# A change to a kernel

A Trainium2 kernel in Tile for eight cores. Each change is traced through the code before it is run; then its result is given, and at the end why.

## The inputs

From the reference program:

~~~python
kernel_name = 'mk_adj_preln_d2_adj_r2_1d5219'
_drawn_inputs = setup_float32
def setup_float32(seed: int=0):
    np.random.seed(seed)
    _w = jnp.asarray
    def _rec_inputs():
        import jax
        import jax.numpy as jnp
        _gk = jax.random.key(0)
        x = -0.0002928 + 1 * jax.random.normal(jax.random.fold_in(_gk, 1), (2048, 256), jnp.float32)
        _a = jax.random.bernoulli(jax.random.fold_in(_gk, 2), 0.0078125, (2048, 2048))
        _a = jnp.logical_or(_a, jnp.swapaxes(_a, -1, -2))
        _a = jnp.logical_or(_a, jnp.eye(2048, dtype=bool))
        _af = _a.astype(jnp.float32)
        _af = _af * jax.random.uniform(jax.random.fold_in(_gk, 3), (2048, 2048), jnp.float32, 0.05, 1000000000.0)
        adj = _af
        return (x, adj)
    x, adj = _rec_inputs()
    def _L0_gnn_setup():
        import jax, jax.numpy as jnp
        import numpy as np
        N_HEADS = 4
        N_HIDDEN = 256
        SLOPE = 0.01
        NEG = -1000000000.0
        key = jax.random.key(0)
        k1, k2, k3, k4 = jax.random.split(key, 4)
        N, F_IN = (4096, 256)
        h = jax.random.normal(k1, (N, F_IN), dtype=jnp.float32)
        W = jax.random.normal(k2, (F_IN, N_HIDDEN * N_HEADS), dtype=jnp.float32) * 0.05
        a = jax.random.normal(k3, (N_HEADS, 2 * N_HIDDEN, 1), dtype=jnp.float32) * 0.05
        adj_mat = jnp.where(jax.random.uniform(k4, (N, N)) < 0.01, 0.0, NEG).astype(jnp.float32)
        return {'h': h, 'adj_mat': adj_mat, 'W': W, 'a': a}
    _L0_gnn_all = _L0_gnn_setup()
    _L0_gnn_in = {k: v for k, v in _L0_gnn_all.items() if k in ('W', 'a')}
    del _L0_gnn_all
    def _L1_gnn_setup():
        import jax, jax.numpy as jnp
        import numpy as np
        N = 4096
        F_IN = 256
        F_OUT = 256
        DENSITY = 0.01
        key = jax.random.key(0)
        k_x, k_adj, k_w, k_b = jax.random.split(key, 4)
        input_features = jax.random.normal(k_x, (N, F_IN), dtype=jnp.float32)
        adj = (jax.random.uniform(k_adj, (N, N)) < DENSITY).astype(jnp.float32)
        idx = jnp.arange(N)
        adj = adj.at[idx, idx].set(1.0)
        W = jax.random.normal(k_w, (F_IN, F_OUT), dtype=jnp.float32) / np.sqrt(F_IN)
        b = jax.random.normal(k_b, (F_OUT,), dtype=jnp.float32) * 0.01
        return {'input_features': input_features, 'adj': adj, 'W': W, 'b': b}
    _L1_gnn_all = _L1_gnn_setup()
    _L1_gnn_in = {k: v for k, v in _L1_gnn_all.items() if k in ('W', 'b')}
    del _L1_gnn_all
    return {'x': x, 'adj': adj, 'L0_gnn_W': _L0_gnn_in['W'], 'L0_gnn_a': _L0_gnn_in['a'], 'L1_gnn_W': _L1_gnn_in['W'], 'L1_gnn_b': _L1_gnn_in['b']}
def setup_float32(seed=0):
    import zlib
    import numpy as np
    out = dict(_drawn_inputs(seed))
    spreads = {}
    factors = {'L1_gnn_b': 6.897}
    for name, (base, spread) in spreads.items():
        noise = np.random.default_rng([zlib.crc32(name.encode()), seed]).standard_normal(out[name].shape)
        drawn = base * np.exp(spread * noise) if base else spread * noise
        out[name] = jnp.asarray(drawn.astype(out[name].dtype))
    for name, factor in factors.items():
        out[name] = (out[name] * factor).astype(out[name].dtype)
    return out
def setup_inputs():
    return {k: jnp.asarray(v).astype(jnp.bfloat16) for k, v in setup_float32(0).items()}
~~~

## The kernel

This version passes the check below. Lines that stand in the diff are not repeated here, as marked.

~~~python
import concourse.bass as bass
import concourse.tile as tile
from concourse import mybir
from concourse.libnrt import PhysicalAddress
from concourse.replica_groups import get_dma_mask_from_physical, logical_to_physical_core_id
BF = mybir.dt.bfloat16
F16 = mybir.dt.float16
F32 = mybir.dt.float32
I32 = mybir.dt.int32
ALU = mybir.AluOpType
ACT = mybir.ActivationFunctionType
AX = mybir.AxisListType
GROUPS = [list(range(8))]
N = 2048
F = 256
# ... lines 16 to 26 stand in the diff
def rank_route(arm, src_rank, dst_rank):
    base = arm.logical - arm.logical % 8
    node = arm.node_id_4
    src = PhysicalAddress.from_phys(logical_to_physical_core_id(base + src_rank, node))
    dst = PhysicalAddress.from_phys(logical_to_physical_core_id(base + dst_rank, node))
    return dst.pnc, dst.rid, get_dma_mask_from_physical(src.phys, dst.phys)
def kernel(tc, ins, outs):
    nc = tc.nc
    x, adj, W, a = ins["x"], ins["adj"], ins["L0_gnn_W"], ins["L0_gnn_a"]
    W1, b1 = ins["L1_gnn_W"], ins["L1_gnn_b"]
    out = outs[0]
# ... lines 38 to 45 stand in the diff
        nc.sync.dma_start(out=a16[:], in_=a[:, :, :].flatten().rearrange("(r p) -> r p", p=128))
        Wt = sb.tile([128, 2, H * F], BF, name="Wt")
        for ft in range(2):
            nc.sync.dma_start(out=Wt[:, ft, :], in_=W[ft * 128 : (ft + 1) * 128, :])
        adjall = sb.tile([128, 2, N], BF, name="adjall")
        adjt = [[adjall[:, t, c * 1024 : (c + 1) * 1024] for c in range(2)] for t in range(2)]
        adjr = adj[:, :].rearrange("(p t) j -> p t j", t=2)
        for t, lo, hi in ((0, 0, 1024), (0, 1024, 2048), (1, 0, 1024), (1, 1024, 1536), (1, 1536, 2048)):
            nc.sync.dma_start(out=adjall[:, t, lo:hi], in_=adjr[:, t, lo:hi])
        W1t = sb.tile([128, 2, F], BF, name="W1t")
# ... lines 56 to 61 stand in the diff
            return src[t][r // 4][:, s : s + 255 : 2]
        nc.scalar.preload_act_table_set("natural_log_exp_and_others")
        identt = sb.tile([128, 128], BF, name="identt")
        nc.gpsimd.memset(identt[:], 0.0)
        nc.gpsimd.affine_select(
            out=identt[:], in_=identt[:], compare_op=ALU.not_equal, fill=1.0,
            base=0, pattern=[[-1, 128]], channel_multiplier=1,
        )
        ident = identt[:]
        ones = sb.tile([128, 256], BF, name="ones")
        nc.vector.memset(ones[:], 1.0)
        hone = ones[:, 0:1]
        epst = sb.tile([128, 1], F32, name="epst")
        nc.vector.memset(epst[:], 1e-5)
        mine = sb.tile([128, 2, FO], BF, name="mine")
        nc.vector.memset(mine[:, :, F:FO], float(H))
        every2 = [sb.tile([128, 8, F], BF, name=f"res{t}") for t in range(2)]
# ... lines 79 to 85 stand in the diff
            st = wk.tile([128, 6], F32, tag="bnst", name="bnst")
            nc.vector.bn_stats(st[:], s)
            mv = sb.tile([128, 2], F32, name=nm + "mv")
            nc.vector.bn_aggr(mv[:], st[:])
            return mv
        def ln_b(mv, nm):
            lnv = wk.tile([128, 1], F32, tag="lnv", name="lnv")
            nc.scalar.activation(lnv[:], mv[:, 1:2], ACT.Ln, bias=epst[:])
            rstd = sb.tile([128, 1], F32, name=nm + "rstd")
            nc.scalar.activation(rstd[:], lnv[:], ACT.Exp, scale=-0.5)
            return rstd
        def ln_relu_dve(d, s, mv, rstd):
            z = wk.tile([128, F], BF, tag="lnz", name="lnz")
            nc.vector.tensor_scalar(z[:], s, mv[:, 0:1], rstd[:], op0=ALU.subtract, op1=ALU.mult)
            nc.vector.tensor_scalar(d, z[:], 0.0, None, op0=ALU.max)
        def ln_nmr(mv, rstd, nm):
            nmr = sb.tile([128, 1], F32, name=nm + "nmr")
            nc.vector.scalar_tensor_tensor(
                nmr[:], in0=mv[:, 0:1], scalar=-1.0, in1=rstd[:], op0=ALU.mult, op1=ALU.mult
            )
            return nmr
        def ln_relu_act(d, s, rstd, nmr):
            nc.scalar.activation(d, s, ACT.Relu, bias=nmr[:], scale=rstd[:])
        amx = {}
        def amax_half(t, c):
            m = wk.tile([128, 512], BF, tag=f"mx{c}", name="mx")
            nc.vector.tensor_tensor(m[:], adjt[t][c][:, 0:512], adjt[t][c][:, 512:1024], op=ALU.max)
            amx[t, c] = m
        def amax_more(t, lo):
            m = amx[t, 0]
            nc.vector.tensor_tensor(m[:], m[:], adjt[t][1][:, lo : lo + 512], op=ALU.max)
        diag = sb.tile([128, 2, 128], BF, name="diag")
        def amax_comb(t):
            m = amx[t, 0]
            nc.vector.tensor_tensor(m[:], m[:], amx[t, 1][:], op=ALU.max)
        def amax_fold(t, w_):
            m = amx[t, 0]
            nc.vector.tensor_tensor(m[:, 0:w_], m[:, 0:w_], m[:, w_ : 2 * w_], op=ALU.max)
        am = sb.tile([128, 2], F32, name="am")
        def amax_max(t, w_):
            nc.vector.tensor_reduce(
                am[:, t : t + 1], amx[t, 0][:, 0:w_], axis=AX.X, op=ALU.max, negate=True
            )
        def amax_diag(t):
            nc.gpsimd.tensor_scalar(diag[:, t, :], ident, am[:, t : t + 1], 1.0, op0=ALU.mult, op1=ALU.mult)
        def true_max_attention(sl):
            ds = bass.ds
            one = lambda nm, shape, dt=BF: sb.tile(shape, dt, name="tm_" + nm)
            Vs = one("Vs", [128, H, 8])
            v32 = V32[:].rearrange("p t h s -> p h s t")
            vview = Vs[:].rearrange("p h (l s t) -> p h l s t", l=2, s=2)
            nc.vector.tensor_copy(vview[:, :, 0], v32)
            nc.vector.tensor_tensor(vview[:, :, 1], v32, vview[:, :, 0], op=ALU.subtract)
            zero = one("zero", [128, 128])
            nc.vector.memset(zero[:], 0.0)
            hTa = one("hTa", [128, 2, 16, 128])
            hr = one("hr", [128, F])
            hTt = one("hTt", [128, 2, 128])
            at = one("at", [128, 16, 128])
            vh = one("vh", [128, 8])
            si = one("si", [128, 1], F32)
            hq = one("hq", [128, 2, 128])
            z = one("z", [128, 16, 128], F32)
            mx = one("mx", [128, 1], F32)
            zs = one("zs", [128, 1], F32)
            E = one("E", [128, 16, 128])
            Er = one("Er", [128, 128])
            ET = one("ET", [128, 128])
            o = one("o", [128, F])
            oT = one("oT", [128, 2, 128])
# ... lines 156 to 163 stand in the diff
            def close(k):
                nc.tensor.matmul(sl[k], lhsT=zero[:], rhs=zero[:], start=False, stop=True)
            def turn(k, src):
                nc.tensor.matmul(sl[k], lhsT=src, rhs=ident, start=True, stop=True)
            with tc.For_i(0, NT, 1) as q:
                nc.vector.tensor_copy(hr[:], hall[:, ds(q, 1), 0:F].rearrange("p o f -> p (o f)"))
                for ft in range(2):
                    turn(ft, hr[:, ft * 128 : (ft + 1) * 128])
                    nc.vector.tensor_copy(hTa[:, ft, ds(q, 1), :].rearrange("f o p -> f (o p)"), sl[ft])
# ... lines 173 to 180 stand in the diff
                    nc.vector.tensor_copy(wc[:], Wt[:, :, ds(h * F, F)])
                    for k in range(4):
                        c = k // 2 * 4 + k % 2
                        nc.tensor.matmul(
                            sl[0][:, 0:1], lhsT=hTt[:, k % 2, :], rhs=vh[:, c : c + 1], start=k == 0, stop=k == 3
                        )
                    nc.vector.tensor_copy(si[:], sl[0][:, 0:1])
                    with tc.For_i(0, NT, 1) as q:
                        nc.vector.tensor_copy(hq[:], hTa[:, :, ds(q, 1), :].rearrange("f k o p -> f k (o p)"))
                        for k in range(4):
                            c = k // 2 * 4 + 2 + k % 2
                            nc.tensor.matmul(
                                sl[0], lhsT=vh[:, c : c + 1].to_broadcast([128, 128]), rhs=hq[:, k % 2],
                                start=k == 0, stop=k == 3,
                            )
                        nc.vector.tensor_scalar(
                            z[:, ds(q, 1), :].rearrange("i o p -> i (o p)"), sl[0], si[:], None, op0=ALU.add
                        )
                    nc.vector.scalar_tensor_tensor(zf, in0=zf, scalar=0.01, in1=zf, op0=ALU.mult, op1=ALU.max)
                    nc.vector.tensor_tensor(z[:], z[:], at[:], op=ALU.add)
                    nc.vector.tensor_reduce(mx[:], zf, axis=AX.X, op=ALU.max, negate=True)
                    nc.scalar.activation(E[:].rearrange("i q p -> i (q p)"), zf, ACT.Exp, bias=mx[:], accum_out=zs[:])
                    nc.vector.tensor_scalar(zs[:], zs[:], float(H), None, op0=ALU.mult)
                    nc.vector.reciprocal(zs[:], zs[:])
                    init(1)
                    init(2)
                    with tc.For_i(0, NT, 1) as q:
                        nc.vector.tensor_copy(Er[:], E[:, ds(q, 1), :].rearrange("i o p -> i (o p)"))
                        nc.vector.tensor_copy(hr[:], hall[:, ds(q, 1), 0:F].rearrange("p o f -> p (o f)"))
                        turn(0, Er[:])
                        nc.vector.tensor_copy(ET[:], sl[0])
                        for k in range(2):
                            nc.tensor.matmul(
                                sl[1 + k], lhsT=ET[:], rhs=hr[:, k * 128 : (k + 1) * 128], start=False, stop=False
                            )
                    for k in range(2):
                        close(1 + k)
                        nc.vector.tensor_scalar(o[:, k * 128 : (k + 1) * 128], sl[1 + k], zs[:], None, op0=ALU.mult)
                    for k in range(2):
                        turn(3 * k, o[:, k * 128 : (k + 1) * 128])
                        nc.vector.tensor_copy(oT[:, k], sl[3 * k])
                    for c in range(2):
                        cs = slice(c * 128, (c + 1) * 128)
                        for k in range(2):
                            nc.tensor.matmul(sl[1 + c], lhsT=oT[:, k], rhs=wc[:, k, cs], start=k == 0, stop=k == 1)
                        acc_ = xa[:, ds(t, 1), cs].rearrange("i o f -> i (o f)")
                        nc.vector.tensor_tensor(acc_, acc_, sl[1 + c], op=ALU.add)
            nc.vector.tensor_copy(xt[:], xa[:])
            nc.vector.memset(Wt[:], 0.0)
        sched = tc.manual_schedule(
            engines={
                mybir.EngineType.PE, mybir.EngineType.Activation, mybir.EngineType.DVE, mybir.EngineType.Pool
            }
        )
        sched.__enter__()
        warmup(14)
        mv0 = ln_a(xt[:, 0, :], "l00")
        rs0 = ln_b(mv0, "l00")
# ... lines 239 to 245 stand in the diff
        z0 = [wk.tile([128, F], BF, tag="lnz", name="lnz") for t in range(2)]
        for t, (mv, rs) in enumerate(((mv0, rs0), (mv1, rs1))):
            nc.vector.tensor_scalar(z0[t][:], xt[:, t, :], mv[:, 0:1], rs[:], op0=ALU.subtract, op1=ALU.mult)
        for t in range(2):
            nc.vector.tensor_scalar(mine[:, t, 0:F], z0[t][:], 0.0, None, op0=ALU.max)
# ... lines 251 to 258 stand in the diff
            eng_copy(WT[ft][:, half * 4 : half * 4 + 4, :], p[:])
        w_trans(0, 0, nc.scalar.copy)
        w_trans(0, 1, nc.vector.tensor_copy)
        w_trans(1, 0, nc.scalar.copy)
        for t in range(2):
            for dt in range(2):
                nc.tensor.transpose(
# ... lines 266 to 280 stand in the diff
            nc.tensor.matmul(
                p[:], lhsT=ones[:, 0:128], rhs=diag[:, t : t + 1, :].to_broadcast([128, 4, 128]),
# ... lines 283 to 289 stand in the diff
                    nc.tensor.matmul(
                        pv[:, ft, h * 2 : h * 2 + 2], lhsT=WT[ft][:, h * 2 + dt, :], rhs=aTv[:, h, dt, :],
                        start=dt == 0, stop=dt == 1,
                    )
        amax_half(0, 0)
        g_trans(0, 0)
        vmm(0, range(H))
        vmm(1, (0, 1))
        g_trans(0, 1)
        vmm(1, (2, 3))
        amax_half(0, 1)
        V = sb.tile([128, 2, H, 2], BF, name="V")
        nc.scalar.copy(V[:].rearrange("p t h s -> p t (h s)"), pv[:])
        amax_comb(0)
        ssq = sb.tile([128, 1], BF, name="ssq")
        vsq = wk.tile([128, 16], F32, tag="vsq", name="vsq")
        with nc.allow_low_precision(reason="compared with a bound that has slack"):
# ... lines 307 to 313 stand in the diff
            for ft in range(2):
                nc.tensor.matmul(
                    pd[:, t, :], lhsT=hT[:, ft, t * 128 : (t + 1) * 128], rhs=V[:, ft, :, 1],
                    start=ft == 0, stop=ft == 1,
                )
        pq = bank([128, 1])
        nc.tensor.matmul(pq[:], lhsT=ones[:, 0:128], rhs=ssq[:], start=True, stop=True)
        amax_half(1, 0)
# ... lines 322 to 346 stand in the diff
        for hp in range(2):
            p = bank([128, 2, F])
            pS.append(p)
            for h2 in range(2):
                for ft in range(2):
                    h = hp * 2 + h2
                    nc.tensor.matmul(
                        p[:, h2, :], lhsT=V[:, ft, h, 0:1].to_broadcast([128, 128]), rhs=hT[:, ft, :],
                        start=ft == 0, stop=ft == 1,
# ... lines 356 to 454 stand in the diff
        rz = sb.tile([128, 2, H], F32, name="rz")
        Y = [sb.tile([128, H, F], BF, name=f"Y{t}") for t in range(2)]
# ... lines 457 to 468 stand in the diff
            pY[t, hp] = p
            for h2 in range(2):
                for ft in range(2):
                    nc.tensor.transpose(p[:, h2, ft, :], Y[t][:, hp * 2 + h2, ft * 128 : (ft + 1) * 128], ident)
        def ycopy(t, hp, act):
            dst = YT[t][:, hp * 2 : hp * 2 + 2]
            if act:
                nc.scalar.copy(dst, pY[t, hp][:])
            else:
                nc.vector.tensor_copy(dst, pY[t, hp][:])
        def resid(t):
            px[t] = bank([128, F], nm="px")
            nc.tensor.matmul(px[t][:], lhsT=ident, rhs=xt[:, t, :], start=True, stop=False)
        def proj(t, hp):
            for h in (2 * hp, 2 * hp + 1):
                for ft in range(2):
                    nc.tensor.matmul(
                        px[t][:], lhsT=YT[t][:, h, ft, :], rhs=Wt[:, ft, h * F : (h + 1) * F],
                        start=False, stop=h == H - 1 and ft == 1,
                    )
        mvs = {}
        def layer_norm(t, between=lambda: None):
            st = wk.tile([128, 6], F32, tag="bnst", name="bnst")
            nc.vector.bn_stats(st[:], px[t][:])
            between()
            mv = sb.tile([128, 2], F32, name=f"l1{t}mv")
            nc.vector.bn_aggr(mv[:], st[:])
            zp = wk.tile([128, F], F32, tag="zp", name="zp")
            nc.vector.tensor_scalar(zp[:], px[t][:], mv[:, 0:1], 0.0, op0=ALU.subtract, op1=ALU.max)
            mvs[t] = mv, zp
        def layer_out(cc, t):
            mv, zp = mvs[t]
            rs = ln_b(mv, f"l1{t}")
            nc.vector.tensor_scalar(h1[t][:], zp[:], rs[:], None, op0=ALU.mult)
            return cc.remote_dma_broadcast_einops(
# ... lines 504 to 520 stand in the diff
            dst = AT[:, jp * 2 : jp * 2 + 2, :]
            if act:
# ... lines 523 to 575 stand in the diff
            for jp in range(2, 8):
                a_trans(jp, jp % 2 == 0)
            for t, inc in ((0, inc0), (1, inc1)):
                cc.wait_inc(cc.sems[t], inc, acquire=[every1[t][:]])
            cc.wait_inc(cc.sems[2], incc, acquire=[cntr[:]])
        for w_ in (512, 256, 128):
            nc.vector.tensor_tensor(acc[:, :, 0:w_], acc[:, :, 0:w_], acc[:, :, w_ : 2 * w_], op=ALU.add)
        nc.vector.tensor_reduce(rows[:], acc[:, :, 0:128], axis=AX.X, op=ALU.add)
        deg = sb.tile([128, 2], F32, name="deg")
        nc.vector.tensor_reduce(deg[:], cntr[:].rearrange("p r t -> p t r"), axis=AX.X, op=ALU.add)
        rdeg = sb.tile([128, 2], F32, name="rdeg")
        nc.vector.reciprocal(rdeg[:], deg[:])
        Z = [bank([128, 2, 128], nm="Z") for t in range(2)]
        def z_part(tj, t, fts=(0, 1)):
            for ft in fts:
                for r in range(8):
                    nc.tensor.matmul(
                        Z[t][:, ft, :], lhsT=every1[tj][:, r, ft * 128 : (ft + 1) * 128],
                        rhs=AT[:, 2 * r + tj, t * 128 : (t + 1) * 128],
                        start=tj == 0 and r == 0 and ft == 0, stop=tj == 1 and r == 7 and ft == 1,
                    )
        z_part(0, 0)
        z_part(0, 1, (0,))
        z_part(1, 0)
        z_part(0, 1, (1,))
        ratio = sb.tile([128, 2], F32, name="ratio")
        nc.vector.tensor_tensor(ratio[:], rows[:], rdeg[:], op=ALU.mult)
        def x1b(t):
            nc.vector.scalar_tensor_tensor(
                x1[:, t, :], in0=b1t[:], scalar=ratio[:, t : t + 1], in1=x1[:, t, :], op0=ALU.mult, op1=ALU.add
            )
        x1b(0)
        with tc.collective(replica_groups=GROUPS, shared_outs=[e[:] for e in every2], sems=2, stream="g2") as cc:
            for t in range(2):
                Zb = sb.tile([128, 2, 128], BF, name=f"Zb{t}")
                nc.scalar.copy(Zb[:, 0, :], Z[t][:, 0, :])
                nc.vector.tensor_copy(Zb[:, 1, :], Z[t][:, 1, :])
                pz = bank([128, F])
                for ft in range(2):
                    nc.tensor.matmul(pz[:], lhsT=Zb[:, ft, :], rhs=W1t[:, ft, :], start=ft == 0, stop=ft == 1)
                nc.vector.scalar_tensor_tensor(
                    every2[t][:, 0, :], in0=pz[:], scalar=rdeg[:, t : t + 1], in1=x1[:, t, :],
                    op0=ALU.mult, op1=ALU.add,
                )
                if t == 0:
                    z_part(1, 1)
                    x1b(1)
            for arm in tc.SwitchCoreId([mybir.EngineType.Pool], n=128):
                rank = arm.logical % 8
                if rank:
                    pid, rid, mask = rank_route(arm, rank, 0)
                    for t in range(2):
                        cc.remote_dma(
                            every2[t][:, rank, :], every2[t][:, 0, :], remote_sem=cc.sems[t],
                            pid=pid, routing_id=rid, dma_engine_mask=mask,
                        )
                else:
                    cc.wait_entry_barrier(synchronizes=[])
                    total = sum(bin(rank_route(arm, r, 0)[2]).count("1") for r in range(1, 8))
                    for t in range(2):
                        cc.wait_inc(cc.sems[t], total, acquire=[every2[t][:]])
        sched.__exit__(None, None, None)
        outr = out[:, :].rearrange("(r p t) f -> p r t f", r=8, t=2)
        for t in range(2):
            nc.sync.dma_start(out=outr[:, :, t, :], in_=every2[t][:])
~~~

## The check

Each version is built for the chip and then run in the instruction-level simulator with its race detector on. The run must end, and the outputs must be finite and agree with the reference within bounds. A version can fail by a data race, a semaphore race, a deadlock, NaN or inf, wrong values, a read of memory that it has not written, or a refusal by the build. The simulator fills memory that was never written with NaN and refuses most reads of bytes that still belong to an earlier tile. Tile gives a tile its slot at its first write; tiles of one tag take their slots in the order in which the code first writes them, while other ready work may be reordered; a deadlock over slots is found when the kernel is built.

## Change 1, to the kernel above

~~~diff
--- before.py
+++ after.py
@@ -16,11 +16,12 @@
 H = 4
 NT = 16
 FO = F + 1
-VSQ_SAFE = (60.0 / 16.2) ** 2
-PROD = (
-    "uB0 uB1 uA0 uA1 pA0 uB2 pA1 uB3 uB4 pC0 uA2 pA2 uB5 pC1 uB6 uA3 pA3 uA4 pC2 pA4 pC3".split()
-)
-CONS = "B0 A0 B1 A1 B2 C0 B3 A2 B4 C1 B5 A3 B6 C2 A4 C3".split()
+VSQ_SAFE = (43.0 / 16.2) ** 2
+KINDS = "AABAABBABCCBBCBAAABBBABBBAABAAAA"
+ORDER = (
+    "u0 u2 u1 u3 u5 p0 p1 u4 p3 u6 p4 u8 u7 u11 p7 p9 u12 p10 u14 u15 u16 p15 u18 p13 u17 p16 u19 p17 u20 u22"
+    " E u21 u23 p21 Y u24 M0 u25 M1 u27 M2 u26 p25 M3 p26 u28 u29 p28 u30 p29 u31 p30 p31"
+).split()
 def input_shard_spec():
     core = ("core_a", "core_b", "hbm")
     return {"x": (core, None), "adj": (core, None)}
@@ -38,8 +39,8 @@
     with tc.sbuf_pool(name="sb", bufs=1) as sb, tc.psum_pool(name="ps", bufs=1) as ps, tc.sbuf_pool(
         name="wk", bufs=4
     ) as wk:
-        def bank(shape, dt=F32, nm="pw"):
-            return ps.tile(shape, dt, tag="b", bufs=8, name=nm)
+        def bank(shape, dt=F32, nm="pw", tag="x"):
+            return ps.tile(shape, dt, tag=tag, bufs=4, name=nm)
         xt = sb.tile([128, 2, F], BF, name="xt")
         nc.sync.dma_start(out=xt[:], in_=x[:, :].rearrange("(p t) f -> p t f", t=2))
         a16 = sb.tile([16, 128], BF, name="a16")
@@ -56,6 +57,8 @@
         nc.sync.dma_start(out=W1t[:], in_=W1[:, :].rearrange("(t p) f -> p t f", p=128))
         b1t = sb.tile([128, F], BF, name="b1t")
         nc.sync.dma_start(out=b1t[:], in_=b1[:].unsqueeze(0).to_broadcast([128, F]))
+        def j_tile(k):
+            return 2 * (k % 8) + k // 8
         def adj_block(src, t, jt):
             r = jt // 2
             s = (r % 4) * 256 + jt % 2
@@ -79,7 +82,7 @@
         for t in range(2):
             nc.gpsimd.memset(every2[t][:], 0.0)
         def warmup(n):
-            w_ = bank([128, 256], nm="warm")
+            w_ = bank([128, 256], nm="warm", tag="y")
             for _ in range(n):
                 nc.tensor.matmul(w_[:], lhsT=ones[:, 0:128], rhs=ones[:], start=True, stop=True)
         def ln_a(s, nm):
@@ -108,7 +111,7 @@
             nc.scalar.activation(d, s, ACT.Relu, bias=nmr[:], scale=rstd[:])
         amx = {}
         def amax_half(t, c):
-            m = wk.tile([128, 512], BF, tag=f"mx{c}", name="mx")
+            m = wk.tile([128, 512], BF, tag=f"mx{c}", bufs=2, name="mx")
             nc.vector.tensor_tensor(m[:], adjt[t][c][:, 0:512], adjt[t][c][:, 512:1024], op=ALU.max)
             amx[t, c] = m
         def amax_more(t, lo):
@@ -138,7 +141,7 @@
             nc.vector.tensor_tensor(vview[:, :, 1], v32, vview[:, :, 0], op=ALU.subtract)
             zero = one("zero", [128, 128])
             nc.vector.memset(zero[:], 0.0)
-            hTa = one("hTa", [128, 2, 16, 128])
+            hTa = AT[:].rearrange("p (k q) i -> p k (q i)", k=2).rearrange("p k (q i) -> p k q i", i=128)
             hr = one("hr", [128, F])
             hTt = one("hTt", [128, 2, 128])
             at = one("at", [128, 16, 128])
@@ -156,8 +159,10 @@
             wc = one("wc", [128, 2, F])
             xa = one("xa", [128, 2, F], F32)
             nc.vector.tensor_copy(xa[:], xt[:])
-            hall = every[:].rearrange("p r (t f) -> p (r t) f", t=2)
-            adjv = adjall[:].rearrange("i t (r p u) -> i t r u p", r=8, u=2)
+            hall = one("hall", [128, NT, F])
+            for u in range(2):
+                nc.vector.tensor_copy(hall[:, u * 8 : u * 8 + 8, :], every[0][u][:, :, 0:F])
+            adjv = adjall[:].rearrange("i t (r p u) -> i t u r p", r=8, u=2)
             zf = z[:].rearrange("i q p -> i (q p)")
             def init(k):
                 nc.tensor.matmul(sl[k], lhsT=zero[:], rhs=zero[:], start=True, stop=False)
@@ -173,8 +178,8 @@
             with tc.For_i(0, 2, 1) as t:
                 nc.vector.tensor_copy(hTt[:], hT[:, :, ds(t * 128, 128)])
                 nc.vector.tensor_copy(
-                    at[:].rearrange("i (r u) p -> i r u p", u=2),
-                    adjv[:, ds(t, 1)].rearrange("i o r u p -> i (o r) u p"),
+                    at[:].rearrange("i (u r) p -> i u r p", u=2),
+                    adjv[:, ds(t, 1)].rearrange("i o u r p -> i (o u) r p"),
                 )
                 with tc.For_i(0, H, 1) as h:
                     nc.vector.tensor_copy(vh[:], Vs[:, ds(h, 1), :].rearrange("p o f -> p (o f)"))
@@ -239,7 +244,7 @@
         mv1 = ln_a(xt[:, 1, :], "l01")
         rs1 = ln_b(mv1, "l01")
         aT = sb.tile([128, 16], BF, name="aT")
-        pa = bank([128, 16], BF)
+        pa = bank([128, 16], BF, tag="y")
         nc.tensor.transpose(pa[:], a16[:], ident[0:16, 0:16])
         nc.vector.tensor_copy(aT[:], pa[:])
         aTv = aT[:].rearrange("p (h s t) -> p h t s", h=H, s=2, t=2)
@@ -251,8 +256,8 @@
         WT = [sb.tile([128, 8, 128], BF, name=f"WT{ft}") for ft in range(2)]
         hT = sb.tile([128, 2, F], BF, name="hT")
         pT = bank([128, 2, F], BF)
-        def w_trans(ft, half, eng_copy):
-            p = bank([128, 4, 128], BF)
+        def w_trans(ft, half, eng_copy, tag="x"):
+            p = bank([128, 4, 128], BF, tag=tag)
             for c in range(4):
                 lo = (half * 4 + c) * 128
                 nc.tensor.transpose(p[:, c, :], Wt[:, ft, lo : lo + 128], ident)
@@ -266,15 +271,16 @@
                     pT[:, dt, t * 128 : (t + 1) * 128], mine[:, t, dt * 128 : (dt + 1) * 128], ident
                 )
         nc.vector.tensor_copy(hT[:], pT[:])
-        w_trans(1, 1, nc.scalar.copy)
+        w_trans(1, 1, nc.scalar.copy, "y")
         GT = sb.tile([128, NT, 2, 128], BF, name="GT")
+        AT = sb.tile([128, NT, F], BF, name="AT")
         pG = {}
-        def g_trans(t, q):
-            p = bank([128, 4, 128], nm="pG")
+        def g_trans(t, q, tag="y"):
+            p = bank([128, 4, 128], nm="pG", tag=tag)
             pG[t, q] = p
             for k in range(4):
                 nc.tensor.matmul(
-                    p[:, k, :], lhsT=adj_block(adjt, t, q * 4 + k), rhs=ident, start=k == 0, stop=False
+                    p[:, k, :], lhsT=adj_block(adjt, t, j_tile(q * 4 + k)), rhs=ident, start=k == 0, stop=False
                 )
         def g_exp(t, q):
             p = pG[t, q]
@@ -283,7 +289,7 @@
                 start=False, stop=True,
             )
             nc.scalar.activation(GT[:, q * 4 : q * 4 + 4, t, :], p[:], ACT.Exp)
-        pv = bank([128, 2, 2 * H])
+        pv = bank([128, 2, 2 * H], tag="y")
         def vmm(ft, heads):
             for h in heads:
                 for dt in range(2):
@@ -307,7 +313,7 @@
             nc.scalar.activation(vsq[:], pv[:].rearrange("p t c -> p (t c)"), ACT.Square, accum_out=ssq[:])
         V32 = sb.tile([128, 2, H, 2], F32, name="V32")
         nc.scalar.copy(V32[:].rearrange("p t h s -> p t (h s)"), pv[:])
-        gate = sb.tile([128, 3], F32, name="gate")
+        gate = sb.tile([128, 2], F32, name="gate")
         flag = sb.tile([1, 1], I32, name="flag")
         pd = bank([128, 2, H])
         for t in range(2):
@@ -322,27 +328,40 @@
         dmine = sb.tile([128, 2, H], F32, name="dmine")
         nc.vector.tensor_scalar(gate[:, 0:1], pq[:], VSQ_SAFE, None, op0=ALU.is_le)
         nc.vector.tensor_scalar(gate[:, 1:2], pq[:], VSQ_SAFE, -0.99, op0=ALU.is_le, op1=ALU.mult)
-        nc.gpsimd.tensor_scalar(gate[:, 2:3], gate[:, 0:1], 0.01, 1.0, op0=ALU.mult, op1=ALU.mult)
         amax_fold(0, 256)
         amax_more(1, 0)
         amax_fold(0, 128)
         nc.scalar.copy(dmine[:], pd[:])
+        vmine = sb.tile([128, 2, H], F32, name="vmine")
+        nc.scalar.activation(vmine[:], pd[:], ACT.Exp, scale=gate[:, 0:1])
         dall = sb.tile([128, 8, 8], F32, name="dall")
-        every = sb.tile([128, 8, 2 * FO], BF, name="every")
-        with tc.collective(
-            replica_groups=GROUPS, shared_outs=[dall[:], every[:]], sems=2, stream="gh"
-        ) as cc:
-            incs = [
-                cc.remote_dma_broadcast_einops(o_, i_, remote_sem=cc.sems[k], repeat="R p f -> S p R f")
-                for k, (o_, i_) in enumerate((
-                    (dall[:], dmine[:].rearrange("p t h -> p (t h)")),
-                    (every[:], mine[:].rearrange("p t f -> p (t f)")),
-                ))
-            ]
-            cc.wait_inc(cc.sems[0], incs[0], acquire=[dall[:]])
-            cc.wait_inc(cc.sems[1], incs[1], acquire=[every[:]])
+        hv = [[sb.tile([128, FO], BF, name=f"hv{h}{t}") for t in range(2)] for h in range(H)]
+        every = [[sb.tile([128, 8, FO], BF, name=f"ev{h}{t}") for t in range(2)] for h in range(H)]
+        cch = tc.collective(
+            replica_groups=GROUPS, shared_outs=[dall[:]] + [e[:] for eh in every for e in eh], sems=9, stream="gh"
+        )
+        cc = cch.__enter__()
+        arrivals, waited = [], []
+        def arrived():
+            for sem, inc, dst in arrivals[len(waited) :]:
+                waited.append(dst)
+                cc.wait_inc(sem, inc, acquire=[dst])
+        def share(dst, src):
+            k = len(arrivals)
+            inc = cc.remote_dma_broadcast_einops(dst, src, remote_sem=cc.sems[k], repeat="R p f -> S p R f")
+            arrivals.append((cc.sems[k], inc, dst))
+            if k == 0:
+                arrived()
+        def share_h(h, t):
+            nc.gpsimd.tensor_scalar(
+                hv[h][t][:], mine[:, t, :], vmine[:, t, h : h + 1], 1.0, op0=ALU.mult, op1=ALU.mult
+            )
+            share(every[h][t][:], hv[h][t][:])
+        share(dall[:], dmine[:].rearrange("p t h -> p (t h)"))
+        share_h(0, 0)
+        share_h(1, 0)
         C = sb.tile([128, H, F], BF, name="C")
-        S99 = sb.tile([128, H, F], F32, name="S99")
+        S99 = sb.tile([128, 2, F], F32, name="S99")
         pS = []
         for hp in range(2):
             p = bank([128, 2, F])
@@ -356,99 +375,73 @@
                     )
         g_trans(0, 2)
         g_trans(0, 3)
-        g_trans(1, 0)
-        g_trans(1, 1)
+        g_trans(1, 0, "x")
+        g_trans(1, 1, "x")
         amax_max(0, 128)
         amax_diag(0)
+        share_h(0, 1)
+        share_h(1, 1)
         amax_more(1, 512)
         amax_max(1, 512)
         amax_diag(1)
-        v = sb.tile([128, NT, H], F32, name="v")
-        w = sb.tile([128, NT, H], F32, name="w")
+        r = sb.tile([128, NT, H], F32, name="r")
         nd = sb.tile([128, NT, H], F32, name="nd")
         dv = dall[:].rearrange("p r (t h) -> p (r t) h", t=2)
-        for hp in range(2):
-            nc.scalar.activation(C[:, hp * 2 : hp * 2 + 2, :], pS[hp][:], ACT.Exp, scale=gate[:, 1:2])
-            if hp == 0:
-                nc.scalar.activation(v[:], dv, ACT.Exp, scale=gate[:, 0:1])
-                nc.scalar.activation(w[:], dv, ACT.Exp, scale=gate[:, 2:3])
-        g_exp(0, 0)
-        g_exp(0, 1)
-        g_exp(1, 0)
-        g_exp(1, 1)
-        for q in (2, 3):
-            g_trans(1, q)
-            g_exp(0, q)
-            g_exp(1, q)
-        nc.scalar.activation(S99[:], C[:], ACT.Ln)
-        dg = sb.tile([128, NT, H], F32, name="dg")
-        nc.gpsimd.tensor_scalar(dg[:], dv, gate[:, 0:1], 1.0, op0=ALU.mult, op1=ALU.mult)
+        nc.scalar.activation(C[:, 0:2, :], pS[0][:], ACT.Exp, scale=gate[:, 1:2])
+        nc.scalar.activation(r[:], dv, ACT.Exp, scale=gate[:, 1:2])
+        nc.scalar.activation(C[:, 2:4, :], pS[1][:], ACT.Exp, scale=gate[:, 1:2])
         nc.gpsimd.tensor_scalar(nd[:], dv, gate[:, 1:2], 1.0, op0=ALU.mult, op1=ALU.mult)
         nc.gpsimd.tensor_scalar(flag[:], gate[0:1, 0:1], 0.5, None, op0=ALU.is_lt)
-        jt_of = {name: i for i, name in enumerate(CONS)}
         Us, Ps = {}, {}
-        def u_dve(n):
-            jt = jt_of[n]
-            U = wk.tile([128, H, F], BF, tag="U", bufs=5, name="U")
-            for h in range(H):
+        def u_dve(i):
+            h0, jt = i // 16 * 2, j_tile(i % 16)
+            U = wk.tile([128, 2, F], BF, tag="U", bufs=8, name="U")
+            for h in range(2):
                 nc.vector.tensor_scalar(
-                    U[:, h, :], C[:, h, :], w[:, jt, h : h + 1], v[:, jt, h : h + 1], op0=ALU.mult, op1=ALU.max
+                    U[:, h, :], C[:, h0 + h, :], r[:, jt, h0 + h : h0 + h + 1], 1.0, op0=ALU.mult, op1=ALU.max
                 )
-            Us[n] = U
-        def u_act(n):
-            jt = jt_of[n]
-            U = wk.tile([128, H, F], BF, tag="UA", bufs=3, name="UA")
-            for h in range(H):
-                nc.scalar.activation(U[:, h, :], S99[:, h, :], ACT.Relu, bias=nd[:, jt, h : h + 1])
-            for h in range(H):
-                nc.scalar.activation(U[:, h, :], U[:, h, :], ACT.Exp, bias=dg[:, jt, h : h + 1])
-            Us[n] = U
-        def product(n, eng):
-            jt = jt_of[n]
-            P = wk.tile([128, H, F], BF, tag="P", bufs=8, name="P")
-            g = GT[:, jt : jt + 1].rearrange("p k t i -> p k (t i)")
-            eng.tensor_tensor(P[:], Us[n][:], g.to_broadcast([128, H, F]), op=ALU.mult)
-            Ps[n] = P
-        for n in CONS:
-            if n[0] == "C":
-                u_act(n)
-        for op in PROD:
-            n = op[1:]
-            if op[0] == "u":
-                u_dve(n)
+            Us[i] = U
+        def u_act(i):
+            h0, jt = i // 16 * 2, j_tile(i % 16)
+            U = wk.tile([128, 2, F], BF, tag="UA", bufs=3, name="UA")
+            for h in range(2):
+                nc.scalar.activation(
+                    U[:, h, :], S99[:, h, :], ACT.Relu, bias=nd[:, jt, h0 + h : h0 + h + 1]
+                )
+            nc.scalar.activation(U[:], U[:], ACT.Exp)
+            Us[i] = U
+        def product(i, eng):
+            P = wk.tile([128, 2, F], BF, tag="P", bufs=26, name="P")
+            g = GT[:, i % 16 : i % 16 + 1].rearrange("p k t i -> p k (t i)")
+            eng.tensor_tensor(P[:], Us[i][:], g.to_broadcast([128, 2, F]), op=ALU.mult)
+            Ps[i] = P
+        pending = [(2, 0), (3, 0), (2, 1), (3, 1)]
+        def dve_step(tok):
+            i = int(tok[1:])
+            if tok[0] == "M":
+                t, c = i // 2, i % 2
+                nc.vector.tensor_scalar(A[t][c][:], adjt[t][c], 0.0, None, op0=ALU.not_equal)
+                if c == 1:
+                    row_acc(t)
+            elif tok[0] == "p":
+                product(i, nc.vector)
             else:
-                product(n, nc.vector)
-            if n[0] == "B":
-                product(n, nc.gpsimd)
-        O = [[bank([128, 512], nm="O") for h in range(H)] for t in range(2)]
-        def attend(n, t):
-            jt = jt_of[n]
-            hj = every[:, jt // 2, (jt % 2) * FO : (jt % 2 + 1) * FO]
-            for h in range(H):
-                nc.tensor.matmul(
-                    O[t][h][:, 0:FO], lhsT=Ps[n][:, h, t * 128 : (t + 1) * 128], rhs=hj,
-                    start=jt == 0, stop=jt == NT - 1,
-                )
-        for n in CONS[:-3]:
-            for t in range(2):
-                attend(n, t)
-        for n in CONS[-3:]:
-            attend(n, 0)
-        for n in CONS[-3:-1]:
-            attend(n, 1)
+                u_dve(i)
+                if KINDS[i] == "B":
+                    product(i, nc.gpsimd)
+                    if pending:
+                        share_h(*pending.pop(0))
+        O = {}
+        def attend(i, h2, t):
+            h, k = i // 16 * 2 + h2, i % 16
+            nc.tensor.matmul(
+                O[h, t][:, 0:FO], lhsT=Ps[i][:, h2, t * 128 : (t + 1) * 128], rhs=every[h][k // 8][:, k % 8, :],
+                start=k == 0, stop=k == NT - 1,
+            )
         A = [[sb.tile([128, N // 2], BF, name=f"A{t}{c}") for c in range(2)] for t in range(2)]
-        def mask(t, c):
-            nc.vector.tensor_scalar(A[t][c][:], adjt[t][c], 0.0, None, op0=ALU.not_equal)
-        for t, c in ((0, 0), (0, 1), (1, 0)):
-            mask(t, c)
         acc = sb.tile([128, 2, N // 2], BF, name="acc")
         def row_acc(t):
             nc.gpsimd.tensor_tensor(acc[:, t], A[t][0][:], A[t][1][:], op=ALU.add)
-        row_acc(0)
-        unsafe = nc.values_load(
-            flag[:],
-            skip_runtime_bounds_check_because="a comparison wrote it",
-        )
         x1 = sb.tile([128, 2, F], F32, name="x1")
         h1 = [sb.tile([128, F], BF, name=f"h1{t}") for t in range(2)]
         every1 = [sb.tile([128, 8, F], BF, name=f"ev1{t}") for t in range(2)]
@@ -457,12 +450,12 @@
         YT = [sb.tile([128, H, 2, 128], BF, name=f"YT{t}") for t in range(2)]
         px = {}
         def recip(t, h):
-            nc.vector.reciprocal(rz[:, t, h : h + 1], O[t][h][:, F:FO])
+            nc.vector.reciprocal(rz[:, t, h : h + 1], O[h, t][:, F:FO])
         def evac(t, h):
             if h % 2 == 0:
-                nc.vector.tensor_scalar(Y[t][:, h, :], O[t][h][:, 0:F], rz[:, t, h : h + 1], None, op0=ALU.mult)
+                nc.vector.tensor_scalar(Y[t][:, h, :], O[h, t][:, 0:F], rz[:, t, h : h + 1], None, op0=ALU.mult)
             else:
-                nc.scalar.activation(Y[t][:, h, :], O[t][h][:, 0:F], ACT.Copy, scale=rz[:, t, h : h + 1])
+                nc.scalar.activation(Y[t][:, h, :], O[h, t][:, 0:F], ACT.Copy, scale=rz[:, t, h : h + 1])
         pY = {}
         def transp(t, hp):
             p = bank([128, 2, 2, 128], BF)
@@ -503,18 +496,17 @@
             return cc.remote_dma_broadcast_einops(
                 every1[t][:], h1[t][:], remote_sem=cc.sems[t], repeat="R p f -> S p R f"
             )
-        AT = sb.tile([128, NT, F], BF, name="AT")
-        pc = bank([128, 8, 2, 2], nm="pc")
+        pc = []
         def colcnt(half):
             for jp in range(half * 4, half * 4 + 4):
                 for k in range(2):
                     for t in range(2):
                         nc.tensor.matmul(
-                            pc[:, jp, k, t : t + 1], lhsT=adj_block(A, t, jp * 2 + k), rhs=hone,
+                            pc[0][:, jp, k, t : t + 1], lhsT=adj_block(A, t, jp * 2 + k), rhs=hone,
                             start=True, stop=True,
                         )
         def a_trans(jp, act):
-            p = bank([128, 2, 2, 128], BF)
+            p = bank([128, 2, 2, 128], BF, tag="y")
             for k in range(2):
                 for t in range(2):
                     nc.tensor.transpose(p[:, k, t, :], adj_block(A, t, jp * 2 + k), ident)
@@ -523,53 +515,105 @@
                 nc.scalar.copy(dst, p[:].rearrange("p k t i -> p k (t i)"))
             else:
                 nc.vector.tensor_copy(dst, p[:].rearrange("p k t i -> p k (t i)"))
+        for t, q in ((0, 0), (0, 1), (1, 0), (1, 1)):
+            g_exp(t, q)
+        nc.scalar.activation(S99[:], C[:, 0:2, :], ACT.Ln)
+        acts = [i for i, n in enumerate(KINDS) if n == "C"]
+        for q in (2, 3):
+            u_act(acts[q - 2])
+            g_trans(1, q)
+            g_exp(0, q)
+            g_exp(1, q)
+        for i in acts[2:]:
+            u_act(i)
+        cut_ = ORDER.index("E")
+        for tok in ORDER[:cut_]:
+            dve_step(tok)
+        arrived()
+        cch.__exit__(None, None, None)
+        for h in range(2):
+            for t in range(2):
+                O[h, t] = bank([128, 512], nm="O")
+        for i, h2 in ((0, 0), (1, 0), (0, 1), (1, 1)):
+            for t in range(2):
+                attend(i, h2, t)
+        for i in range(2, 16):
+            for h2 in range(2):
+                for t in range(2):
+                    attend(i, h2, t)
+        for t in range(2):
+            for h in range(2, H):
+                O[h, t] = bank([128, 512], nm="O", tag="y")
+        def attends(i, ts=(0, 1)):
+            for h2 in range(2):
+                for t in ts:
+                    attend(i, h2, t)
+        for i in range(16, 20):
+            attends(i)
+        unsafe = nc.values_load(
+            flag[:],
+            skip_runtime_bounds_check_because="a comparison wrote it",
+        )
+        for h in (1, 0):
+            for t in range(2):
+                recip(t, h)
+        for t in range(2):
+            for h in range(2):
+                evac(t, h)
+        with tc.If(unsafe > 0):
+            true_max_attention([O[h, t][:, 384:512] for h in range(2) for t in range(2)])
+        transp(0, 0)
+        transp(1, 0)
+        ycopy(1, 0, True)
+        for tok in ORDER[cut_ + 1 :]:
+            if tok == "Y":
+                ycopy(0, 0, False)
+            else:
+                dve_step(tok)
+        attends(20)
+        attends(21)
+        for t in range(2):
+            resid(t)
+            proj(t, 0)
+        for i in range(22, 26):
+            attends(i)
+        for i in range(26, 32):
+            attends(i, (0,))
+        for i in range(26, 31):
+            attends(i, (1,))
         cnts = sb.tile([128, 8, 2], F32, name="cnts")
         cntr = sb.tile([128, 8, 2], F32, name="cntr")
         rows = sb.tile([128, 2], F32, name="rows")
         with tc.collective(
             replica_groups=GROUPS, shared_outs=[every1[0][:], every1[1][:], cntr[:]], sems=3, stream="g1"
         ) as cc:
-            for h in (1, 0, 3, 2):
+            for h in (3, 2):
                 recip(0, h)
-            for h in (0, 1, 2, 3):
+            for h in (2, 3):
                 evac(0, h)
-            mask(1, 1)
-            row_acc(1)
-            transp(0, 0)
             transp(0, 1)
-            ycopy(0, 0, False)
-            ycopy(0, 1, True)
-            attend(CONS[-1], 1)
-            with tc.If(unsafe > 0):
-                true_max_attention([O[1][h][:, 384:512] for h in range(H)])
-            resid(0)
-            proj(0, 0)
-            for h in (0, 1):
-                recip(1, h)
-            for h in (0, 1):
-                evac(1, h)
-            for h in (2, 3):
+            ycopy(0, 1, False)
+            attends(31, (1,))
+            proj(0, 1)
+            for h in (3, 2):
                 recip(1, h)
             for h in (2, 3):
                 evac(1, h)
-            transp(1, 0)
-            proj(0, 1)
-            ycopy(1, 0, True)
+            pc.append(bank([128, 8, 2, 2], nm="pc", tag="y"))
+            colcnt(0)
             transp(1, 1)
-            resid(1)
-            layer_norm(0, lambda: ycopy(1, 1, False))
-            colcnt(0)
-            proj(1, 0)
+            ycopy(1, 1, True)
+            layer_norm(0)
+            inc0 = layer_out(cc, 0)
+            colcnt(1)
             proj(1, 1)
-            inc0 = layer_out(cc, 0)
             a_trans(0, True)
             layer_norm(1)
             inc1 = layer_out(cc, 1)
             for t in range(2):
                 nc.scalar.copy(x1[:, t, :], px[t][:])
             a_trans(1, False)
-            colcnt(1)
-            nc.vector.tensor_reduce(cnts[:], pc[:], axis=AX.X, op=ALU.add)
+            nc.vector.tensor_reduce(cnts[:], pc[0][:], axis=AX.X, op=ALU.add)
             incc = cc.remote_dma_broadcast_einops(
                 cntr[:], cnts[:], remote_sem=cc.sems[2], rearrange="R p S f -> S p R f"
             )
~~~

### Trace

1. The diff in order.
 - `VSQ_SAFE` goes from 60 to 43. `KINDS`/`ORDER` (32 items of 2 heads) replace `CONS`/`PROD`.
 - `bank`: one tag of 8 becomes tags `x` and `y`, 4 banks each.
 - `j_tile` permutes j tiles. `mx` gets bufs=2.
 - `true_max_attention`: `hTa` becomes a view of `AT`, `hall` a copy, `at` is reordered.
 - `gate` loses column 2. `vmine`, `hv` and eight `every` tiles are new. Collective `gh` gets 9 semaphores and stays open longer.
 - `U`, `UA`, `P` are halved in size, with `P` bufs=26. `S99` covers two heads. `v`, `w`, `dg` give way to `r`.
 - `O` is keyed `[h, t]`, half in each tag. The `If` moves before `g1`. `pc` and `a_trans` use `y`.

2. Algebra. The old item was max(exp(-0.99s)·exp(0.01d), exp(d)). Dividing by exp(d) gives max(C·r, 1) with `r` = exp(-0.99d), and `u_dve` writes `op0=ALU.mult, op1=ALU.max` against 1.0. The missing exp(d) is in `hv` = `mine`·`vmine`. Is the denominator scaled too? `mine[:, t, :]` includes column F, memset to `float(H)`, so yes. `u_act` computes Exp(Relu(S99 + nd)) = max(1, C·r), the same value. Closed.

3. Does any C item need heads 2 or 3, which `S99` lacks? In `KINDS`, C stands at 9, 10 and 13, all below 16, so `h0` is 0. Closed.

4. Indices. k=0, 7, 8, 15 give `j_tile` 0, 14, 1, 15. `GT` slot k holds block `j_tile(k)`; `product` reads slot `i % 16`; `r` is read at `j_tile(i % 16)` of the `(r t)` view; `attend` reads `every[h][k // 8][:, k % 8, :]`. For k=8 all name rank 0, t=1. In the fallback, `hall` slot u*8+r matches `"i (u r) p"` of `at`. Closed.

5. Token coverage. Before E, u covers 0–8, 11, 12, 14–20 and 22; after E, 21 and 23–31. Only 9, 10 and 13 are absent, and `u_act` makes those. The p tokens are 0,1,3,4,7,9,10,15,13,16,17, then 21,25,26,28–31: every A and C once, each after its u. The B items get their product on Pool. M0–M3 write all four `A` tiles before `colcnt`. `pending` pops at u2, u5, u6 and u8, so all eight `share_h` calls precede `arrived()`. Later B items find the list empty.

6. Semaphores. `arrivals` reaches 9 entries with k = 0..8, matching `sems=9`, one transfer set each. `arrived()` at k=0 waits for `dall`; the second call slices `arrivals[1:]` and waits for eight. Can the first wait hang across cores? Each core sends `dmine` before it waits, and `dmine` depends only on local work. The eight sends also precede the eight waits. No increment can meet another wait. Each semaphore has a single destination, which fits the Trainium skill's DMA page: one semaphore per in-flight slot, as intermediate counts prove nothing.

7. Tag `y`, in first-write order: warm, pa, w_trans(1,1), pG(0,0) fill four. `pv` (first written in `vmm`) takes warm's slot, pG(0,1) pa's, pG(0,2) w_trans's. pG(0,3) needs `pv` gone; its last reader, the copy into `V32`, is earlier on ACT. pG(1,2) follows `g_exp(0,0)` and pG(1,3) follows `g_exp(0,1)`. O[2..3, t] come after all `g_exp`. `pc` and `a_trans` follow the evacuation of those O tiles.

8. Tag `x`: pT and three w_trans, then pd, pq, pS0, pS1. pG(1,0) and pG(1,1) take the slots of pd and pq, in the order in which these are released. pd needs its readers `dmine` and `vmine` done; `vmine` waits for `gate`, written by DVE from pq, whose matmul PE has already issued. O[0..1, t] take four slots after C and `g_exp(1, ·)`. pY(0,0), pY(1,0), px0, px1 follow `evac` and the `If`. transp(0,1) needs token Y, issued earlier on DVE; transp(1,1) needs `ycopy(1, 0, True)`, earlier on ACT. Z takes the two pY slots and `pz` those of px, read out into `x1` by then. No cycle.

9. `P` under the manual engine order. Could DVE block on `P` before PE's attends are issued? Products before E: 11 p tokens plus 11 B items (2,5,6,8,11,12,14,18,19,20,22) = 22, within 26. After E: P23, P21, P24, P27 make 26; p25 is the 27th and needs a free slot. `attends` up to 19 stand before it on PE and wait on no later DVE work. Six slots are needed and twenty items are consumed. Closed.

10. `U`, bufs=8: first writes 0,2,1,3,5,4,6,8, then u7. By then p0, p1, p3, p4 stand before it on DVE, and Pool frees the B slots from inputs already written. `UA` has three tiles in three slots.

11. PSUM groups. Each O[h, t] has its own bank. i=0 starts, i=15 stops heads 0–1; i=16 and 31 do so for heads 2–3. The interleave 0,1 for h2=0 then 0,1 for h2=1 keeps k ascending per bank. The fallback's `start=True` clears bits in O banks of heads 0–1, as the Trainium skill's PSUM page says for a whole bank, but those groups have stopped, and `recip`/`evac` read them before the `If`.

12. Fallback. Unsafe makes `gate` 0, so `vmine` = exp(0) = 1 and `every[0]` equals `mine`. `hTa` scratch in `AT` is later overwritten by all eight `a_trans`. `xt` and `Wt` are changed before `resid` and `proj`. Expected sum of V squares: 4096 · 0.04² ≈ 6.55 against (43/16.2)² ≈ 7.05, so either branch may matter; both trace correctly, though lines 164–172 are partly left out.

13. Operands. Pool's new `tensor_scalar` reads only SBUF `mine` and `vmine`; `vmine` is written from PSUM by ACT in F32. `gate[:, 2:3]` has no remaining reader. Rows of `every` are 514 bytes, a multiple of the 2-byte element; the Trainium skill asks no more of a plain DMA's address. Rounding `hv` to bf16 costs about 0.4%, ordinary for bf16 data.

14. SBUF, roughly in KiB: inputs, `every2`, constants 25; `tm_` tiles 31; WT, hT, GT, AT 21; `every` and `hv` 36.5; C, S99, small tiles 5; A through Zb 32; work pool 48. Near 199 against about 208, so more than 5 KiB remains, though a few declarations are unseen.

15. No step reached a fault. The riskiest new access is p25's `P` slot, closed by `attends` emitted ahead of it; next are the eight `every` tiles, closed by `arrived()` before the first `attend`. Residual risk lies in space and in the builder's handling of the longer collective. The forecast is a pass.

Verdict before the run: it passes the check (chance of passing: 77 in 100).

### Result

The version passed the check.

## Why change 1 passed

A near version deadlocked:

~~~text
concourse.bass_interp.DeadlockException: Deadlock detected!
Tile P_504 (needed by I-505, InstTensorTensor from kernel.py::409) is waiting for a slot of tag 'P' (without tag= or offset=, a tile's tag is its name) of pool 'wk' (bufs=20); all of that tag's slots are held by P_408, P_421, P_425, P_427, P_432, P_437, P_441, P_446, P_456, P_458, P_460, P_465, P_467, P_472, P_480, P_485, P_487, P_492, P_497, P_499.
If the tiles on a line above must be live at the same time, raise bufs= for their tag or give some of them another tag.
Core 0, ins I-510, InstTensorTensor from kernel.py::409 deadlocked waiting for instruction I-505, InstTensorTensor from kernel.py::409 to start in instruction I-510
[cut]
~~~

From that version to this one (the hunks that bear on the fault; 8 others are left out):

~~~diff
--- before.py
+++ after.py
@@ -400,10 +407,10 @@
             for h in range(2):
                 nc.scalar.activation(
-                    U[:, h, :], S99[:, h0 + h, :], ACT.Relu, bias=nd[:, jt, h0 + h : h0 + h + 1]
+                    U[:, h, :], S99[:, h, :], ACT.Relu, bias=nd[:, jt, h0 + h : h0 + h + 1]
                 )
             nc.scalar.activation(U[:], U[:], ACT.Exp)
             Us[i] = U
         def product(i, eng):
-            P = wk.tile([128, 2, F], BF, tag="P", bufs=20, name="P")
+            P = wk.tile([128, 2, F], BF, tag="P", bufs=26, name="P")
             g = GT[:, i % 16 : i % 16 + 1].rearrange("p k t i -> p k (t i)")
             eng.tensor_tensor(P[:], Us[i][:], g.to_broadcast([128, 2, F]), op=ALU.mult)
~~~

The tightest point is the number of `P` tiles that the code writes before its first `attend`, whose reads free them. `ORDER` up to `E` makes 22 products: 11 p tokens on DVE and 11 B items on Pool. Every `attend` stands after `cch.__exit__(None, None, None)` in the code, so `bufs=26` in `product` holds all 22, with 4 spare.

The near version had `bufs=20`. In written order the first twenty products are 2, 5, 0, 1, 3, 6, 4, 8, 11, 7, 9, 12, 10, 14, 15, 18, 13, 16, 19, 17. The 21st is item 20 and the 22nd item 22, both Pool products. The message fits: twenty `P` tiles hold every slot, `P_504` waits for one, and I-510 waits for I-505 to start. I-505 is likely item 20 and I-510 item 22, since the message names neither. The attends that would free slots read `every`, so they are likely held behind the `cc.wait_inc` calls that acquire it, which follow these products in Pool's written order.

The rule comes from the message: tiles of one tag that must be live at the same time need as many `bufs`. After `E`, items 23, 21, 24 and 27 fill the 26, and item 25 reuses a slot that the earlier-issued attends of items 0 to 19 free.

The trace in hindsight. The forecast was right. Step 9 decided it: its 22 against 26 recounts correctly, as do its 27th product and the six slots needed from that product on.

Step 12 is false: "4096 · 0.04² ≈ 6.55". `pv` holds 128·2·8 = 2048 values, giving about 3.28 against 7.05, so these inputs are expected well inside the bound.

Step 6 is false where it says "before it waits": `cc.wait_inc` executes nothing; later accesses of `dall` wait for the count.

Step 15 names "p25's `P` slot" as riskiest, which is a judgement; the near version, with fewer slots, stopped earlier, at the 21st product, before `E`.

Step 12 is also false where it says "lines 164–172 are partly left out", and step 14 where it says "a few declarations are unseen": the listing and the diff together print every line. The pass settles space, slots and the longer collective in the checker; it leaves the chip open.

To carry over. When a change places products ahead of all their consumers under a manual engine order, and the consumers are held behind those products, as by a `cc.wait_inc` written after them, count the tiles of the tag written before the first consumer in the code and compare that count with `bufs`.
